# Reordering the first attention layer's per-batch schedule: score rounds, value matmuls, context loads and router calls interleaved more finely

A Trainium2 kernel in Tile, reviewed for correctness before it was run.

## The reference

~~~python
import numpy as np
import jax
import jax.numpy as jnp
def _softmax(x, axis=-1):
    return jax.nn.softmax(x, axis=axis)
def _gelu(x):
    return jax.nn.gelu(x, approximate=True)
def _silu(x):
    return jax.nn.silu(x)
def _sigmoid(x):
    return jax.nn.sigmoid(x)
def _layernorm(x, axis=-1, eps=1e-05):
    m = jnp.mean(x, axis=axis, keepdims=True)
    v = jnp.var(x, axis=axis, keepdims=True)
    return (x - m) / jnp.sqrt(v + eps)
def _scatter_add(tgt, idx, src, axis=0):
    return tgt.at[idx].add(src)
def _segment_sum(src, seg, n):
    return jax.ops.segment_sum(src, seg, n)
kernel_name = 'mk_xattn_ffn_d2_seqx_r8_ca89b7'
def setup_inputs(seed: int=0):
    np.random.seed(seed)
    _w = jnp.asarray
    def _rec_inputs():
        import jax
        import jax.numpy as jnp
        _rk = jax.random.key(seed)
        x = 7.22e-05 + 1 * jax.random.normal(jax.random.fold_in(_rk, 1), (64, 128, 128), jnp.float32)
        _lenS = 128 - jax.random.randint(jax.random.fold_in(_rk, 7), (64,), 0, max(1, 128 // 4) + 1, jnp.int32)
        _lenS2 = 120 - jax.random.randint(jax.random.fold_in(_rk, 8), (64,), 0, max(1, 120 // 4) + 1, jnp.int32)
        fside_BxSxS_0 = 4.13588e-05 + 0.999923 * jax.random.normal(jax.random.fold_in(_rk, 11), (64, 128, 128), jnp.float32)
        _ctx_1024P = jax.random.normal(jax.random.fold_in(_rk, 12), (64, 16, 128), jnp.float32)
        _ctx_1024c = jax.random.dirichlet(jax.random.fold_in(_rk, 512), 0.3 * jnp.ones((16,), jnp.float32), (64, 120))
        _ctx_1024t = jnp.einsum('bsk,bkd->bsd', _ctx_1024c, _ctx_1024P)
        _ctx_1024t = _ctx_1024t * jax.lax.rsqrt(jnp.mean(jnp.square(_ctx_1024t)) + 1e-12) * 0.953939
        ctx_1024 = -0.000761806 + 0.999296 * (_ctx_1024t + 0.3 * jax.random.normal(jax.random.fold_in(_rk, 612), (64, 120, 128), jnp.float32))
        return (x, fside_BxSxS_0, ctx_1024)
    x, fside_BxSxS_0, ctx_1024 = _rec_inputs()
    def _L0_xattn_setup():
        import jax, jax.numpy as jnp
        import numpy as np
        DIM = 128
        HEADS = 16
        HEAD_DIM = DIM // HEADS
        B, N1, N2, SLOTS = (8, 128, 128, 64)
        key = jax.random.key(seed)
        ks = jax.random.split(key, 12)
        s = 1.0 / np.sqrt(DIM)
        return {'x1': jax.random.normal(ks[0], (B, N1, DIM), dtype=jnp.float32), 'x2': jax.random.normal(ks[1], (B, N2, DIM), dtype=jnp.float32), 'memory_k': jax.random.normal(ks[2], (B, SLOTS, DIM), dtype=jnp.float32), 'memory_v': jax.random.normal(ks[3], (B, SLOTS, DIM), dtype=jnp.float32), 'Wq': jax.random.normal(ks[4], (DIM, DIM), dtype=jnp.float32) * s, 'bq': jnp.zeros((DIM,), dtype=jnp.float32), 'Wk': jax.random.normal(ks[5], (DIM, DIM), dtype=jnp.float32) * s, 'bk': jnp.zeros((DIM,), dtype=jnp.float32), 'Wv': jax.random.normal(ks[6], (DIM, DIM), dtype=jnp.float32) * s, 'bv': jnp.zeros((DIM,), dtype=jnp.float32), 'Wp': jax.random.normal(ks[7], (DIM, DIM), dtype=jnp.float32) * s, 'bp': jnp.zeros((DIM,), dtype=jnp.float32)}
    _L0_xattn_all = _L0_xattn_setup()
    _L0_xattn_in = {k: v for k, v in _L0_xattn_all.items() if k in ('Wq', 'bq', 'Wk', 'bk', 'Wv', 'bv', 'Wp', 'bp')}
    del _L0_xattn_all
    def _L0_ffn_setup():
        import jax, jax.numpy as jnp
        import numpy as np
        TOP_K = 2
        key = jax.random.key(seed)
        k1, k2, k3, k4 = jax.random.split(key, 4)
        B, S, H, F, E = (2, 256, 128, 352, 8)
        hidden_states = jax.random.normal(k1, (B, S, H), dtype=jnp.float32)
        wqkv = jax.random.normal(k2, (3 * E, H), dtype=jnp.float32) * 0.02
        w1 = jax.random.normal(k3, (E, 2 * F, H), dtype=jnp.float32) * 0.02
        w2 = jax.random.normal(k4, (E, H, F), dtype=jnp.float32) * 0.02
        return {'hidden_states': hidden_states, 'wqkv': wqkv, 'w1': w1, 'w2': w2}
    _L0_ffn_all = _L0_ffn_setup()
    _L0_ffn_in = {k: v for k, v in _L0_ffn_all.items() if k in ('wqkv', 'w1', 'w2')}
    del _L0_ffn_all
    def _L1_xattn_setup():
        import jax, jax.numpy as jnp
        import numpy as np
        D_MODEL = 128
        NUM_HEADS = 16
        def _split_heads(x, num_heads):
            B, S, D = x.shape
            return x.reshape(B, S, num_heads, D // num_heads).transpose(0, 2, 1, 3)
        key = jax.random.key(seed)
        ks = jax.random.split(key, 11)
        B, S, D = (2, 256, D_MODEL)
        s = 1.0 / np.sqrt(D)
        return {'queries': jax.random.normal(ks[0], (B, S, D), jnp.float32), 'keys': jax.random.normal(ks[1], (B, S, D), jnp.float32), 'values': jax.random.normal(ks[2], (B, S, D), jnp.float32), 'W_q': jax.random.normal(ks[3], (D, D), jnp.float32) * s, 'b_q': jnp.zeros((D,), jnp.float32), 'W_k': jax.random.normal(ks[4], (D, D), jnp.float32) * s, 'b_k': jnp.zeros((D,), jnp.float32), 'W_v': jax.random.normal(ks[5], (D, D), jnp.float32) * s, 'b_v': jnp.zeros((D,), jnp.float32), 'W_o': jax.random.normal(ks[6], (D, D), jnp.float32) * s, 'b_o': jnp.zeros((D,), jnp.float32)}
    _L1_xattn_all = _L1_xattn_setup()
    _L1_xattn_in = {k: v for k, v in _L1_xattn_all.items() if k in ('W_q', 'b_q', 'W_k', 'b_k', 'W_v', 'b_v', 'W_o', 'b_o')}
    del _L1_xattn_all
    def _L1_ffn_setup():
        import jax, jax.numpy as jnp
        import numpy as np
        E = 8
        K = 2
        R = 64
        ALPHA = 128.0
        SCALING = ALPHA / R
        key = jax.random.key(seed)
        k0, k1, k2, k3 = jax.random.split(key, 4)
        B, S, D = (4, 512, 128)
        x = jax.random.normal(k0, (B, S, D), jnp.float32)
        Wg = jax.random.normal(k1, (E, D), jnp.float32) * 0.02
        bg = jnp.zeros((E,), jnp.float32)
        W1 = jax.random.normal(k2, (E, R, D), jnp.float32) * (1.0 / np.sqrt(D))
        W2 = jax.random.normal(k3, (E, D, R), jnp.float32) * 0.02
        return {'x': x, 'Wg': Wg, 'bg': bg, 'W1': W1, 'W2': W2}
    _L1_ffn_all = _L1_ffn_setup()
    _L1_ffn_in = {k: v for k, v in _L1_ffn_all.items() if k in ('Wg', 'bg', 'W1', 'W2')}
    del _L1_ffn_all
    return {'x': x, 'fside_BxSxS_0': fside_BxSxS_0, 'ctx_1024': ctx_1024, 'L0_xattn_Wq': _L0_xattn_in['Wq'], 'L0_xattn_bq': _L0_xattn_in['bq'], 'L0_xattn_Wk': _L0_xattn_in['Wk'], 'L0_xattn_bk': _L0_xattn_in['bk'], 'L0_xattn_Wv': _L0_xattn_in['Wv'], 'L0_xattn_bv': _L0_xattn_in['bv'], 'L0_xattn_Wp': _L0_xattn_in['Wp'], 'L0_xattn_bp': _L0_xattn_in['bp'], 'L0_ffn_wqkv': _L0_ffn_in['wqkv'], 'L0_ffn_w1': _L0_ffn_in['w1'], 'L0_ffn_w2': _L0_ffn_in['w2'], 'L1_xattn_W_q': _L1_xattn_in['W_q'], 'L1_xattn_b_q': _L1_xattn_in['b_q'], 'L1_xattn_W_k': _L1_xattn_in['W_k'], 'L1_xattn_b_k': _L1_xattn_in['b_k'], 'L1_xattn_W_v': _L1_xattn_in['W_v'], 'L1_xattn_b_v': _L1_xattn_in['b_v'], 'L1_xattn_W_o': _L1_xattn_in['W_o'], 'L1_xattn_b_o': _L1_xattn_in['b_o'], 'L1_ffn_Wg': _L1_ffn_in['Wg'], 'L1_ffn_bg': _L1_ffn_in['bg'], 'L1_ffn_W1': _L1_ffn_in['W1'], 'L1_ffn_W2': _L1_ffn_in['W2']}
def reference(x, fside_BxSxS_0, ctx_1024, L0_xattn_Wq, L0_xattn_bq, L0_xattn_Wk, L0_xattn_bk, L0_xattn_Wv, L0_xattn_bv, L0_xattn_Wp, L0_xattn_bp, L0_ffn_wqkv, L0_ffn_w1, L0_ffn_w2, L1_xattn_W_q, L1_xattn_b_q, L1_xattn_W_k, L1_xattn_b_k, L1_xattn_W_v, L1_xattn_b_v, L1_xattn_W_o, L1_xattn_b_o, L1_ffn_Wg, L1_ffn_bg, L1_ffn_W1, L1_ffn_W2):
    import jax
    import jax.numpy as jnp
    def _L0_xattn_ref(x1, x2, memory_k, memory_v, Wq, bq, Wk, bk, Wv, bv, Wp, bp):
        import jax, jax.numpy as jnp
        import numpy as np
        DIM = 128
        HEADS = 16
        HEAD_DIM = DIM // HEADS
        B, N1, N2, SLOTS = (8, 128, 128, 64)
        Bn, Nq, C = x1.shape
        H, D = (HEADS, HEAD_DIM)
        scale = D ** (-0.5)
        q = (x1 @ Wq + bq).reshape(Bn, Nq, H, D).transpose(0, 2, 1, 3)
        k = x2 @ Wk + bk
        v = x2 @ Wv + bv
        k = jnp.concatenate([k, memory_k], axis=1)
        v = jnp.concatenate([v, memory_v], axis=1)
        Nkv = k.shape[1]
        k = k.reshape(Bn, Nkv, H, D).transpose(0, 2, 1, 3)
        v = v.reshape(Bn, Nkv, H, D).transpose(0, 2, 1, 3)
        attn = jnp.einsum('bhqd,bhkd->bhqk', q, k) * scale
        attn = jax.nn.softmax(attn, axis=-1)
        out = jnp.einsum('bhqk,bhkd->bhqd', attn, v)
        out = out.transpose(0, 2, 1, 3).reshape(Bn, Nq, C)
        return out @ Wp + bp
    def _L0_ffn_ref(hidden_states, wqkv, w1, w2):
        import jax, jax.numpy as jnp
        import numpy as np
        TOP_K = 2
        b, s, h = hidden_states.shape
        E = w1.shape[0]
        mixed = hidden_states @ wqkv.T
        q, k, v = jnp.split(mixed, 3, axis=-1)
        q = q.astype(jnp.float32)
        k = k.astype(jnp.float32)
        v = v.astype(jnp.float32)
        attn = jax.nn.softmax(q[..., :, None] * k[..., None, :], axis=-1)
        logits = jnp.einsum('bsej,bsj->bse', attn, v).reshape(-1, E)
        top_logits, idx = jax.lax.top_k(logits, TOP_K)
        scores = jax.nn.softmax(top_logits.astype(jnp.float32), axis=-1).astype(hidden_states.dtype)
        N = b * s
        x = hidden_states.reshape(N, h)
        token_ids = jnp.repeat(jnp.arange(N), TOP_K)
        expert_ids = idx.reshape(-1)
        x_rep = x[token_ids]
        out = jnp.zeros_like(x_rep)
        for e in range(E):
            h1 = x_rep @ w1[e].T
            a, g = jnp.split(h1, 2, axis=-1)
            he = jax.nn.silu(a) * g @ w2[e].T
            out = out + jnp.where((expert_ids == e)[:, None], he, jnp.zeros((), out.dtype))
        out = out * scores.reshape(-1, 1)
        combined = out.reshape(N, TOP_K, h).sum(axis=1)
        return combined.reshape(b, s, h)
    def _L1_xattn_ref(queries, keys, values, W_q, b_q, W_k, b_k, W_v, b_v, W_o, b_o):
        import jax, jax.numpy as jnp
        import numpy as np
        D_MODEL = 128
        NUM_HEADS = 16
        def _split_heads(x, num_heads):
            B, S, D = x.shape
            return x.reshape(B, S, num_heads, D // num_heads).transpose(0, 2, 1, 3)
        H = NUM_HEADS
        Q = _split_heads(queries @ W_q.T + b_q, H)
        K = _split_heads(keys @ W_k.T + b_k, H)
        V = _split_heads(values @ W_v.T + b_v, H)
        d = Q.shape[-1]
        scores = jnp.einsum('bhqd,bhkd->bhqk', Q, K) / jnp.sqrt(jnp.asarray(d, Q.dtype))
        attn = jax.nn.softmax(scores, axis=-1)
        out = jnp.einsum('bhqk,bhkd->bhqd', attn, V)
        B, _, S, _ = out.shape
        out = out.transpose(0, 2, 1, 3).reshape(B, S, -1)
        return out @ W_o.T + b_o
    def _L1_ffn_ref(x, Wg, bg, W1, W2):
        import jax, jax.numpy as jnp
        import numpy as np
        E = 8
        K = 2
        R = 64
        ALPHA = 128.0
        SCALING = ALPHA / R
        orig_shape = x.shape
        D = orig_shape[-1]
        xf = x.reshape(-1, D)
        logits = xf @ Wg.T + bg
        top_gates, top_idx = jax.lax.top_k(logits, K)
        top_gates = jax.nn.softmax(top_gates, axis=-1)
        h = jax.nn.gelu(jnp.einsum('nd,erd->enr', xf, W1), approximate=False)
        eout = SCALING * jnp.einsum('enr,edr->ned', h, W2)
        sel = jnp.take_along_axis(eout, top_idx[:, :, None], axis=1)
        out = jnp.sum(top_gates[:, :, None] * sel, axis=1)
        return out.reshape(orig_shape)
    x = x + _L0_xattn_ref(_layernorm(x, axis=-1), fside_BxSxS_0, ctx_1024, ctx_1024, L0_xattn_Wq, L0_xattn_bq, L0_xattn_Wk, L0_xattn_bk, L0_xattn_Wv, L0_xattn_bv, L0_xattn_Wp, L0_xattn_bp)
    x = x + _L0_ffn_ref(_layernorm(x, axis=-1), L0_ffn_wqkv, L0_ffn_w1, L0_ffn_w2)
    x = x + _L1_xattn_ref(_layernorm(x, axis=-1), ctx_1024, ctx_1024, L1_xattn_W_q, L1_xattn_b_q, L1_xattn_W_k, L1_xattn_b_k, L1_xattn_W_v, L1_xattn_b_v, L1_xattn_W_o, L1_xattn_b_o)
    x = x + _L1_ffn_ref(_layernorm(x, axis=-1), L1_ffn_Wg, L1_ffn_bg, L1_ffn_W1, L1_ffn_W2)
    return x
_drawn_inputs = setup_inputs
def setup_inputs(seed=0):
    import zlib
    import numpy as np
    out = dict(_drawn_inputs(seed))
    spreads = {'L0_xattn_bq': (0.0, 0.282),
     'L0_xattn_bk': (0.0, 0.433),
     'L0_xattn_bv': (0.0, 0.1),
     'L0_xattn_bp': (0.0, 0.1),
     'L1_xattn_b_q': (0.0, 0.324),
     'L1_xattn_b_k': (0.0, 0.8),
     'L1_xattn_b_v': (0.0, 0.1),
     'L1_xattn_b_o': (0.0, 0.1),
     'L1_ffn_bg': (0.0, 0.1)}
    factors = {'L0_ffn_wqkv': 6.669, 'L0_ffn_w1': 6.176, 'L0_ffn_w2': 5.792}
    for name, (base, spread) in spreads.items():
        noise = np.random.default_rng([zlib.crc32(name.encode()), seed]).standard_normal(out[name].shape)
        drawn = base * np.exp(spread * noise) if base else spread * noise
        out[name] = jnp.asarray(drawn.astype(out[name].dtype))
    for name, factor in factors.items():
        out[name] = (out[name] * factor).astype(out[name].dtype)
    return out
~~~

## The kernel before

This version passed the check below.

Parts that the change does not touch are left out, as marked.

~~~python
from contextlib import ExitStack
import concourse.bass as bass
import concourse.tile as tile
from concourse import mybir
from concourse.masks import make_identity
from concourse._compat import with_exitstack
F32 = mybir.dt.float32
I32 = mybir.dt.int32
AF = mybir.ActivationFunctionType
ALU = mybir.AluOpType
AX = mybir.AxisListType
PSUM = bass.MemoryType.PSUM
ET = mybir.EngineType
ORDERED = {ET.PE, ET.Activation, ET.DVE, ET.Pool}
B = 64
GB = 4
NG = B // GB
S = 128
D = 128
H = 16
HD = 8
NV = 2
NS = 4
KF = 128
KC = 120
E = 8
ROW = D + E
F = 352
NF = 3
TT = 256
CAP = B * S + TT
NTL = (2 * B * S + E * (TT - 1)) // TT
GA = 10
NA = (2 * GA * GB * S - E * (TT - 1)) // TT
R = 64
EPS = 1e-5
SCALE = HD ** -0.5
BIG = 3.0e38
@with_exitstack
def transformer_kernel(ctx, tc, a, out):
    nc = tc.nc
    const = ctx.enter_context(tc.tile_pool(name="const", bufs=1))
    resid = ctx.enter_context(tc.tile_pool(name="resid", bufs=1))
    xg = []
    for g in range(NG):
        t = resid.tile([S, GB, D], F32, name=f"x_{g}", tag=f"x_{g}")
# ... lines 47 to 54 left out
    ident = const.tile([128, 128], F32, name="ident")
    make_identity(nc, ident)
    power = const.tile([128, 1], F32, name="power")
    nc.vector.memset(power, -0.5)
    def load_const(name, shape, src):
        t = const.tile(shape, F32, name=f"c_{name}", tag=f"c_{name}")
# ... lines 61 to 73 left out
    stat = ctx.enter_context(tc.tile_pool(name="stat", bufs=4))
    rows = ctx.enter_context(tc.tile_pool(name="rows", bufs=2))
    class Norm:
        def __init__(self, n):
            self.mv = const.tile([S, B, 2], F32, name=f"mv_{n}", tag=f"mv_{n}")
            self.rstd = const.tile([S, B], F32, name=f"rstd_{n}", tag=f"rstd_{n}")
            self.n = n
            self.halves = {}
        def stats(self, b):
            if self.n < 2:
                if b % GB == 0:
                    self.halves[b // GB] = stat.tile(
# ... lines 86 to 89 left out
            st = stat.tile([S, 6], F32, name="st", tag="st")
            nc.vector.bn_stats(st, xg[b // GB][:, b % GB, :])
            nc.vector.bn_aggr(self.mv[:, b, :], st)
        def alone(self, b0, b1, xn):
            for b in range(b0, b1):
                st = stat.tile([S, 6], F32, name="st", tag="st")
# ... lines 96 to 105 left out
        def put_together(self, g):
# ... lines 107 to 109 left out
            d = stat.tile([S, 2, GB], F32, name="d", tag="d")
# ... lines 111 to 131 left out
        def normed(self, g, pool=rows, bufs=2, width=D, xn=None, js=range(GB)):
            if xn is None:
                xn = pool.tile([S, GB, width], F32, name="xn", tag="xn", bufs=bufs)
# ... lines 135 to 146 left out
    keep = ctx.enter_context(tc.tile_pool(name="keep", bufs=1))
    K2, VS, NM = [], [], []
    for s in range(2):
        k = keep.tile([128, NV, GB, KF + KC], F32, name=f"k2_{s}", tag=f"k2_{s}")
        K2.append(k)
        v = keep.tile([KF, GB, H // 2, 2, 32], F32, name=f"v_{s}", tag=f"v_{s}")
        VS.append([v])
        m = keep.tile([S, 2, 128], F32, name=f"nm_{s}", tag=f"nm_{s}")
# ... lines 155 to 185 left out
    def attention(layer, w, norm, first, aside):
# ... lines 187 to 190 left out
        with ExitStack() as es:
            work = es.enter_context(tc.tile_pool(name=f"work{layer}", bufs=2))
            banks = es.enter_context(tc.tile_pool(name=f"banks{layer}", bufs=8, space=PSUM))
            k2 = [t[:, :, :, :nk] for t in K2]
            vs = [[cv[0][:n0]] for cv in VS]
            if first:
                for s in range(2):
                    v = work.tile([128, GB, H // 2, 2, 32], F32, name="vc", tag="vc")
# ... lines 199 to 202 left out
            def loads(g):
                n = KF if first else KC
                t = work.tile([D, GB, n], F32, name="kvT", tag="kvT")
# ... lines 206 to 221 left out
            def mtile():
                return banks.tile([128, 512], F32, name="bank", tag="bank")
            def prep_x(g):
                xnT = work.tile([D, GB * S], F32, name="xnT", tag="xnT", bufs=1)
                norm.turned(normed.pop(g), mtile(), xnT)
                xnTs[g] = xnT
                q4s[g] = work.tile([128, GB, NS, S], F32, name="q4", tag="q4", bufs=3 if first else 2)
                if not first:
                    qfs[g] = work.tile([128, GB, S], F32, name="qf", tag="qf")
# ... lines 231 to 249 left out
            def prep_heads(g):
                k4s[g] = work.tile([128, NS, GB, KC], F32, name="k4", tag="k4")
# ... lines 252 to 257 left out
            def prep_batch(j):
                if j == 0:
                    xnT = work.tile([D, GB * S], F32, name="xnT", tag="xnT", bufs=1)
                    xnTs[0] = xnT
                    q4s[0] = work.tile([128, GB, NS, S], F32, name="q4", tag="q4", bufs=3)
                made = aside.normed(j)
                cols = slice(j * S, (j + 1) * S)
                pt = mtile()
# ... lines 266 to 281 left out
                        elif (j, half) == (0, 1):
                            prep_x(1)
                        elif j == 1:
                            prep_q(1, half)
                            if half:
                                prep_heads(1)
                    elif g < NG:
                        pieces = (
                            (), (lambda: prep_k(g), lambda: prep_heads(g)),
                            (lambda: prep_v(g), lambda: prep_x(g)),
                            (lambda: prep_q(g, 0), lambda: prep_q(g, 1)),
                        )[j]
                        if half < len(pieces):
                            pieces[half]()
                    return
                if half == 0 and it < GB - 1:
                    prep_batch(it + 1)
                if (it, half) == (0, 1):
                    prep_v(0)
                    norm_of(1)
                if (it, half) == (1, 1):
                    biased(0)
                if (it, half) == (2, 1):
                    prep_x(1)
                if (it, half) == (3, 0):
                    prep_q(1, 0)
                    prep_q(1, 1)
                if (j, half) == (3, 1):
                    if g + 1 < NG:
                        prep_x(g + 1)
                elif g >= NG:
                    return
                elif j == 0 and it:
                    prep_q(g, half)
                elif (j, half) == (2, 0):
                    prep_v(g)
                elif (j, half) == (2, 1):
                    prep_k(g)
            def max_bank(b, ra, v):
                g, j = divmod(b, GB)
                r = slice(32 * ra, 32 * ra + 32)
                slots = range(2 * v, 2 * v + 2) if first else range(NS)
                pa = mtile()[:, : len(slots) * nk].rearrange("q (s k) -> q s k", k=nk)
                def mm(u, s):
                    nc.tensor.matmul(
                        pa[:, u, :], lhsT=q4s[g][r, j, s, :], rhs=k2[g % 2][r, s // 2, j, :],
                        start=True, stop=True,
                    )
                half = len(slots) // 2
                parts = [
                    lambda p=p: [mm(u, s) for u, s in enumerate(slots) if u // half == p]
                    for p in range(2)
                ]
                if not first:
                    parts = [
                        lambda: nc.tensor.matmul(
                            pa, lhsT=qfs[g][r, j, :], rhs=k4s[g][r, :, j, :], start=True, stop=True
                        ),
                        lambda: None,
                    ]
                def reduce():
                    nc.vector.tensor_reduce(
                        nm[b % 2].rearrange("q i (a s) -> q a i s", s=16)[
                            :, 2 * ra + v : 2 * ra + v + len(slots) // 2, :, 0
                        ],
                        pa.rearrange("q (v i) k -> q v i k", i=2), AX.X, ALU.max, negate=True,
                    )
                return parts, reduce
            def score_bank(b, ra, c):
                g, j = divmod(b, GB)
                k0, n = chunks[c]
                r = slice(32 * ra, 32 * ra + 32)
                pb = mtile()
                def mm(v):
                    nc.tensor.matmul(
                        pb[:n, v * 256 : (v + 1) * 256],
                        lhsT=k2[g % 2][r, v, j, k0 : k0 + n],
                        rhs=q4s[g][r, j, 2 * v : 2 * v + 2, :].rearrange("p s q -> p (s q)"),
                        start=True, stop=True,
                    )
                def exp():
                    nc.scalar.activation(ps_[b][:n, c, ra, :], pb[:n], AF.Exp, scale=SCALE)
                return [lambda: mm(0), lambda: mm(1)], exp
            def round_(ba, bc, rnd):
                one, two = ((0, 2), (1, 3)) if rnd % 2 == 0 else ((1, 3), (0, 2))
                left = [max_bank(ba, ra, rnd // 2) for ra in one] if ba is not None else []
                right = [score_bank(bc, ra, rnd // 2) for ra in two] if bc is not None else []
                banks = [x for pair in zip(left, right) for x in pair] if left and right else left + right
                for u in range(2):
                    for parts, _ in banks:
                        parts[u]()
                for _, after_ in banks:
                    after_()
            def shift(b):
                g, j = divmod(b, GB)
                pm = mtile()[:, : 2 * S]
                for i in range(2):
                    nc.tensor.transpose(pm[:, i * S : (i + 1) * S], nm[b % 2][:, i, :], ident)
                for v in range(NV):
                    q = q4s[g][:, j, 2 * v : 2 * v + 2, :].rearrange("p i q -> p (i q)")
                    nc.vector.scalar_tensor_tensor(
                        q, pm, smask[:, v : v + 1], q, ALU.mult, ALU.add
                    )
            def values(b, v):
                g, j = divmod(b, GB)
                if v == 0:
                    pavs[b] = mtile()
                pav = pavs[b]
                p = ps_[b]
                for i in range(2):
                    for c, (_, n) in enumerate(chunks):
                        for ra in range(4):
                            nc.tensor.matmul(
                                pav[32 * ra : 32 * ra + 32, v * S : (v + 1) * S],
                                lhsT=vs[g % 2][c][:, j, 4 * v + ra, i, :],
                                rhs=p[:n, c, ra, (2 * v + i) * S : (2 * v + i + 1) * S],
                                start=(i == 0 and c == 0), stop=(i == 1 and c == nc_ - 1),
                            )
            def out1(b):
                ov = rows.tile([128, NV * S], F32, name="ov", tag="ov")
                nc.scalar.copy(ov, pavs.pop(b)[:, : NV * S])
                ots[b] = ov
            def out2(b):
                ov = ots.pop(b)
                pt = mtile()
                for v in range(NV):
                    nc.tensor.transpose(pt[:, v * 128 : (v + 1) * 128], ov[:, v * S : (v + 1) * S], ident)
                pt = pt[:, : NV * 128].rearrange("q (h w) -> q h w", w=16)
                rs = stat.tile([S, H], F32, name="rs", tag="rs")
                aside.probe = rs[0:1, 0:1]
                nc.vector.reciprocal(rs, pt[:, :, HD])
                o = rows.tile([S, H, HD], F32, name="o", tag="o")
                nc.vector.tensor_tensor(
                    o, pt[:, :, 0:HD], rs.unsqueeze(2).to_broadcast([S, H, HD]), ALU.mult
                )
                pts[b] = o
            def out3(b):
                pt = mtile()
                nc.tensor.transpose(pt[:, :S], pts.pop(b).rearrange("q h d -> q (h d)"), ident)
                oT = rows.tile([D, S], F32, name="oT", tag="oT")
                nc.scalar.copy(oT, pt[:, :S])
                oTs[b] = oT
            def out4(b):
                po = mtile()
                nc.tensor.matmul(po[:, :D], lhsT=oTs.pop(b), rhs=w["wo"], start=True, stop=True)
                pos_[b] = po
            def out5(b):
                xr = xg[b // GB][:, b % GB, :]
                nc.vector.tensor_tensor(xr, xr, pos_.pop(b)[:, :D], ALU.add)
                aside.made(b)
            def norm_of(g):
                if g < NG:
                    normed[g] = norm.normed(g)
                    biased(g)
            def biased(g):
                nc.gpsimd.tensor_tensor(
                    xg[g], xg[g], w["bo"].unsqueeze(1).to_broadcast([S, GB, D]), ALU.add
                )
            if first:
                loads(0)
                yield
                context_k(0)
                yield
                context_v(0)
                loads(1)
                yield
                prep_k(0)
                prep_batch(0)
                yield
            else:
                ps_[0] = work.tile([128, nc_, 4, 512], F32, name="p", tag="p")
                loads(1)
                for g in range(2):
                    normed[g] = READY[g]
                prep_x(0)
                prep_heads(0)
                prep_q(0, 0)
                prep_q(0, 1)
            oTs, pos_ = {}, {}
            for it in range(B + 5):
                def on(back, *steps):
                    b = it - back
                    if 0 <= b < B:
                        for f in steps:
                            f(b)
                def rounds(*which):
                    ba = it if it < B else None
                    bc = it - 2 if 0 <= it - 2 < B else None
                    for r in which:
                        if ba is not None or bc is not None:
                            round_(ba, bc, r)
                if first and it % GB == 2:
                    norm_of(it // GB + 2)
                if 2 <= it <= B + 1 and it - 2 not in ps_:
                    ps_[it - 2] = work.tile([128, nc_, 4, 512], F32, name="p", tag="p")
                if it % GB == 0 and 0 < it // GB + 1 < NG:
                    if it:
                        loads(it // GB + 1)
                vals = (lambda b: values(b, 0), lambda b: values(b, 1), out1)
                if first:
                    rounds(0, 1)
                    on(5, out4)
                    on(1, shift)
                    on(5, out5)
                    aside.ahead(it)
                    aside.call(it, mtile)
                    on(3, *vals)
                    if it % GB == 2 and it // GB + 1 < NG:
                        context(it // GB + 1)
                    prep(it, 0)
                    aside.call(it, mtile)
                    rounds(2, 3)
                    on(4, out3)
                    on(3, out2)
                    prep(it, 1)
                    aside.end(it, work, mtile)
                else:
                    on(3, *vals)
                    rounds(0, 1)
                    aside.piece(mtile)
                    prep(it, 0)
                    on(4, out3)
                    on(3, out2)
                    on(5, out4)
                    aside.call(it, mtile)
                    prep(it, 1)
                    on(1, shift)
                    on(5, out5)
                    aside.ahead(it)
                    if it > GB and it % GB == 1:
                        norm_of(it // GB + 1)
                    aside.fetch_for(it)
                    aside.call(it, mtile)
                ps_.pop(it - 3, None)
                yield
            aside.rest(mtile)
    QM = 2 * GB
    order = const.tile([128, E], F32, name="order")
    for e in range(E):
        nc.vector.memset(order[:, e : e + 1], float(E - e))
    class Router:
        def __init__(self, pool, layer, norm, nlog, wr, logits, chosen, xnT_of, parts, when=(8, 9)):
            self.rp = pool
            self.norm, self.nlog, self.wr = norm, nlog, wr
            self.when, self.layer = when, layer
            self.logits, self.chosen, self.xnT_of, self.parts = logits, chosen, xnT_of, parts
            self.lg, self.rows, self.mtile, self.t = {}, {}, None, -1
            self.done, self.last, self.probe = 0, [], None
            self.gens = [self.back(), self.front(), self.sent()]
            self.due = [0, 0, 0]
        def call(self, probe, mtile):
            self.mtile, self.probe = mtile, probe
            self.t += 1
            for k, gen in enumerate(self.gens):
                if self.due[k] <= self.t:
                    self.due[k] = next(gen, 1 << 30)
        def rest(self, mtile):
            self.mtile = mtile
            self.t = 1 << 20
            while min(self.due) < 1 << 30:
                self.call(None, mtile)
        def sent(self):
            while self.last or min(self.due[:2]) < 1 << 30:
                if self.last:
                    self.last.pop(0)(self.probe)
                yield self.t + (2 if self.t < 2 * B else 1)
        def front(self):
            for q, gs in enumerate(self.parts):
                for u, g in enumerate(gs):
                    made_at, at = self.when
                    yield 2 * (GB * g + made_at)
                    self.norm.roots(GB * g, GB * g + GB)
                    made = self.norm.normed(g, self.rp, 6, ROW)
                    yield 2 * (GB * g + at)
                    xnT = self.xnT_of(g)
                    self.norm.turned(made, self.mtile(), xnT)
                    yield 2 * (GB * g + at) + 1
                    if u == 0:
                        self.lg[q] = self.rp.tile([S, QM, 3 * E], F32, name="lg", tag="lg", bufs=2)[
                            :, :, : self.nlog
                        ]
                        self.rows[q] = []
                    self.rows[q].append(made)
                    pl = self.mtile()[:, : GB * self.nlog]
                    for j in range(GB):
                        nc.tensor.matmul(
                            pl[:, j * self.nlog : (j + 1) * self.nlog],
                            lhsT=xnT[:, j * S : (j + 1) * S], rhs=self.wr, start=True, stop=True,
                        )
                    nc.vector.tensor_copy(
                        self.lg[q][:, u * GB : u * GB + GB, :],
                        pl.rearrange("p (b l) -> p b l", b=GB),
                    )
                self.done = q + 1
        def back(self):
            for q, gs in enumerate(self.parts):
                while self.done <= q:
                    yield 0
                n = len(gs) * GB
                lg = self.lg.pop(q)[:, :n, :]
                l = []
                yield from self.logits(self, lg, n, l)
                yield from self.best(l[0], n, l)
                yield from self.chosen(self, gs[0] * GB, n, self.rows.pop(q), *l[1:])
        def tl(self, name, n, w=E):
            return self.rp.tile([S, QM, w], F32, name=name, tag=name)[:, :n, :]
        def best(self, lg, n, l):
            tl = self.tl
            def wide(x):
                return x.to_broadcast([S, n, E])
            order_b = order.unsqueeze(1).to_broadcast([S, n, E])
            def first_at(l, m, name):
                eq = tl("eq", n)
                nc.vector.tensor_tensor(eq, l, wide(m), ALU.is_equal)
                nc.vector.tensor_tensor(eq, eq, order_b, ALU.mult)
                at = tl("at", n, 1)
                nc.vector.tensor_reduce(at, eq, AX.X, ALU.max)
                one = tl(name, n)
                nc.vector.tensor_tensor(one, order_b, wide(at), ALU.is_equal)
                return one
            m1, m2 = tl("m1", n, 1), tl("m2", n, 1)
            nc.vector.tensor_reduce(m1, lg, AX.X, ALU.max)
            yield 0
            one1 = first_at(lg, m1, "one1")
            yield 0
            cap = tl("cap", n)
            nc.vector.tensor_scalar(cap, one1, -BIG, BIG / 2.0, ALU.mult, ALU.add)
            rest = tl("rest", n)
            nc.vector.tensor_tensor(rest, lg, cap, ALU.min)
            nc.vector.tensor_reduce(m2, rest, AX.X, ALU.max)
            yield 0
            one2 = first_at(rest, m2, "one2")
            yield 0
            e2 = tl("e2", n, 1)
            nc.vector.tensor_tensor(e2, m2, m1, ALU.subtract)
            nc.scalar.activation(e2, e2, AF.Exp)
            yield 0
            l += [one1, one2, e2]
        def shares(self, e2, n, of=1.0):
            s1, s2 = self.tl("s1", n, 1), self.tl("s2", n, 1)
            nc.vector.tensor_scalar(s1, e2, 1.0 / of, 1.0 / of, ALU.mult, ALU.add)
            nc.vector.reciprocal(s1, s1)
            nc.vector.tensor_tensor(s2, e2, s1, ALU.mult)
            return s1, s2
    def logits0(rt, mix, n, l):
        shape = [S, n, E, E]
        q = mix[:, :, 0:E].unsqueeze(3).to_broadcast(shape)
        k = mix[:, :, E : 2 * E].unsqueeze(2).to_broadcast(shape)
        v = mix[:, :, 2 * E : 3 * E].unsqueeze(2).to_broadcast(shape)
        p = rt.rp.tile([S, QM, E, E], F32, name="pp", tag="pp")[:, :n]
        r1, r2 = rt.tl("r1", n), rt.tl("r2", n)
        nc.gpsimd.tensor_tensor(p, q, k, ALU.mult)
        yield 0
        nc.vector.tensor_reduce(r1, p, AX.X, ALU.max)
        nc.gpsimd.tensor_tensor(p, p, r1.unsqueeze(3).to_broadcast(shape), ALU.subtract)
        yield 0
        nc.scalar.activation(p, p, AF.Exp)
        yield 0
        nc.vector.tensor_reduce(r1, p, AX.X, ALU.add)
        nc.gpsimd.tensor_tensor(p, p, v, ALU.mult)
        yield 0
        nc.vector.tensor_reduce(r2, p, AX.X, ALU.add)
        yield 0
        nc.vector.reciprocal(r1, r1)
        nc.vector.tensor_tensor(r2, r2, r1, ALU.mult)
        l.append(r2)
    def logits1(rt, lg, n, l):
        nc.vector.tensor_tensor(lg, lg, bg.unsqueeze(1).to_broadcast([S, n, E]), ALU.add)
        l.append(lg)
        yield 0
    hbm = ctx.enter_context(tc.tile_pool(name="hbm", bufs=1, space=bass.MemoryType.DRAM))
    xs = hbm.tile([E * CAP, ROW], F32, name="xs", tag="xs")
    ys = hbm.tile([NTL * TT, D], F32, name="ys", tag="ys")
    place = ctx.enter_context(tc.tile_pool(name="place", bufs=1))
    at = place.tile([S, B, 2], I32, name="at", tag="at")
    posns = place.tile([S, 2, B], F32, name="posns", tag="posns")
    chosen = place.tile([S, 2, B, E], F32, name="chosen", tag="chosen")
    spacer = place.tile([1, 1], F32, name="spacer", tag="spacer")
    zero = place.tile([S, 2, ROW], F32, name="zero", tag="zero")
    nc.vector.memset(zero, 0.0)
    filled = []
    DEEP = 4
    scatters, spare = [], []
    def scatter(probe, j, k, xn):
        if probe is None:
            nc.gpsimd.memset(spacer, 0.0)
        else:
            nc.gpsimd.tensor_copy(spacer, probe)
        s = nc.gpsimd.indirect_dma_start(
            xs, bass.IndirectOffsetOnAxis(at[:, j, k : k + 1], 0), xn, None
        )
        if scatters:
            tc.declare_no_dep(
                s.ins, group="scatters", keep=[scatters[-DEEP].ins] if len(scatters) >= DEEP else [],
                reason="rows of their own",
            )
        tc.add_to_no_dep_group("scatters", s.ins)
        scatters.append(s)
    def dispatch(rt, q0, n, made, one1, one2, e2):
        m = rt.tl("m", n)
        nc.vector.tensor_tensor(m, one1, one2, ALU.add)
        two = [rt.tl(f"share{k}", n) for k in range(2)]
        for k, (one, share) in enumerate(zip((one1, one2), rt.shares(e2, n))):
            nc.gpsimd.tensor_copy(chosen[:, k, q0 : q0 + n, :], one)
            nc.gpsimd.tensor_tensor(two[k], one, share.to_broadcast([S, n, E]), ALU.mult)
        for u, xn in enumerate(made):
            part = slice(u * GB, u * GB + GB)
            nc.gpsimd.tensor_tensor(xn[:, :, D:], two[0][:, part, :], two[1][:, part, :], ALU.add)
        yield 0
        pm = rt.mtile()[:, : 2 * n * E].rearrange("p (u q e) -> p u q e", u=2, e=E)
        for u, w in enumerate((upper, ones)):
            nc.tensor.matmul(
# ... lines 694 to 696 left out
        counts = rt.rp.tile([S, 2, E, QM], F32, name="counts", tag="counts")[:, :, :, :n]
        nc.vector.tensor_copy(counts, pm.rearrange("p u q e -> p u e q"))
        yield 0
        sums = rt.rp.tile([S, 1 + E * QM], F32, name="sums", tag="sums")[:, : 1 + E * n]
        nc.vector.memset(sums[:, 0:1], 0.0)
        flat = rt.rp.tile([S, E * QM], F32, name="flat", tag="flat")[:, : E * n]
# ... lines 703 to 708 left out
        start = rt.rp.tile([S, E], F32, name="start", tag="start")
        nc.vector.tensor_tensor(start, filled[-1] if filled else first_row, low[:, :, 0], ALU.subtract)
        after = place.tile([S, E], F32, name=f"filled_{q0}", tag=f"filled_{q0}")
# ... lines 712 to 714 left out
        row = rt.rp.tile([S, E, QM], F32, name="row", tag="row")[:, :, :n]
# ... lines 716 to 725 left out
    rp = ctx.enter_context(tc.tile_pool(name="route", bufs=1))
    until_tiles = ctx.enter_context(ExitStack())
    lists_ = until_tiles.enter_context(tc.tile_pool(name="lists", bufs=1))
    back = place.tile([S, B, 2], I32, name="back", tag="back")
    def small(name, shape, dt=F32):
        return lists_.tile(shape, dt, name=name, tag=name)
    TILES = {}
    U = CAP // TT
    ROUND = 1.5 * 2**23
    row_number = lists_.tile([128, 1], F32, name="row_number", tag="row_number")
# ... lines 736 to 884 left out
    SLOTS = 5
    READY = []
    def tile_stage(work, mtile):
# ... lines 888 to 890 left out
        def slot(t):
            if t % SLOTS < 3:
                s = work.tile([128, GB, NS, S], F32, name="q4", tag="q4", bufs=3)
                return s.rearrange("p b s q -> p (b s q)")
            s = work.tile([128, GB, H // 2, 2, 32], F32, name="vc", tag="vc")
# ... lines 896 to 934 left out
        def hidden(t):
            w, xT = w_of[t], xT_of.pop(t)
            p = work.tile([128, 2, 4, 512], F32, name="p", tag="p").rearrange("p c a n -> p (c a n)")
# ... lines 938 to 967 left out
        def first_results(t):
# ... lines 969 to 971 left out
            if step == 0:
                y = work.tile([D, GB, KF], F32, name="kvT", tag="kvT")
# ... lines 974 to 1004 left out
        def between(t):
            rt = aside0.router
            if min(rt.due) < 1 << 30:
                for _ in range(2):
                    rt.call(probes[-1], mtile)
            elif zeros_left and "top" in TILES:
                zeros(zeros_left.pop(0))
# ... lines 1012 to 1017 left out
            if t == NA:
                kvT = work.tile([D, GB, KF], F32, name="kvT", tag="kvT")
# ... lines 1020 to 1054 left out
    class Aside0(Ahead):
# ... lines 1056 to 1059 left out
        def xnT_of(self, g):
            return self.router.rp.tile([D, GB * S], F32, name="xnT", tag="xnT", bufs=1)
# ... lines 1062 to 1065 left out
        def begin(self):
            self.xn = rows.tile([S, GB, D], F32, name="xn", tag="xn", bufs=2)
# ... lines 1068 to 1071 left out
        def made(self, b):
            norms[1].stats(b)
        def call(self, it, mtile):
            self.router.call(self.probe, mtile)
            next(self.steps, None)
        def end(self, it, work, mtile):
# ... lines 1078 to 1089 left out
    wr0 = const.tile([D, 3 * E], F32, name="c_wqkvT", tag="c_wqkvT")
# ... lines 1091 to 1132 left out
    class Aside1:
        def __init__(self, pool):
            self.pool, self.got, self.b = pool, {}, 2 * GB
            self.xnTs, self.gates, self.ready = {}, [], []
            for k in range(2):
                t = pool.tile([S, QM, 32], F32, name=f"gates_{k}", tag=f"gates_{k}")
# ... lines 1139 to 1145 left out
        def fetch(self, n):
            for b in range(self.b, min(self.b + n, B)):
                if b % 2 == 0:
                    self.got[b // 2] = self.pool.tile([S, 2, 2, D], F32, name="yb", tag="yb", bufs=4)
# ... lines 1150 to 1173 left out
        def xnT_of(self, g):
            self.xnTs[g] = self.pool.tile([D, GB * S], F32, name="xnT", tag="xnT", bufs=3)
# ... lines 1176 to 1185 left out
        def experts(self):
            for g in range(NG):
# ... lines 1188 to 1193 left out
                gT = self.pool.tile([128, S], F32, name="gT", tag="gT", bufs=1)
                nc.scalar.copy(gT, pt)
                xnT = self.xnTs.pop(g)
                hT = self.pool.tile([128, 4, GB * S], F32, name="h1", tag="h1", bufs=1)
# ... lines 1198 to 1215 left out
                for j0 in range(0, GB, 2):
# ... lines 1217 to 1229 left out
                    yield
        def call(self, it, mtile):
            self.router.call(None, mtile)
        def piece(self, mtile):
            self.mtile = mtile
            next(self.work, None)
        def rest(self, mtile):
            self.mtile = mtile
            while next(self.work, self) is not self:
                for _ in range(3):
                    self.router.call(None, mtile)
    with ExitStack() as es:
        aside1 = Aside1(es.enter_context(tc.tile_pool(name="yb", bufs=1)))
# ... lines 1243 to 1245 left out
def _laid_out(inp):
    import numpy as np
    A = {k: np.asarray(v) for k, v in inp.items()}
# ... lines 1249 to 1309 left out
def kernel(**inputs):
# ... lines 1311 to 1314 left out
    for name, v in _laid_out(inputs).items():
        arrays[f"in_{name}"] = v
        args[name] = nc.dram_tensor(
            f"in_{name}", v.shape, mybir.dt.from_np(v.dtype), kind="ExternalInput"
        ).ap()
    out = nc.dram_tensor("out_x", (B, S, D), F32, kind="ExternalOutput").ap()
# ... lines 1321 to 1325 left out
~~~

## The change

The first attention layer's loop issues its work in larger blocks: two score rounds, both value passes, then two more rounds. The change splits these blocks so that each round of max and score matmuls is followed by other work. The reductions and exponentials of one round then have time to drain before the next round needs PSUM banks. The set of steps per trip stays the same, and so does the number of `aside.call` invocations.

~~~diff
--- before.py
+++ after.py
@@ -478,20 +478,23 @@
                     if it:
                         loads(it // GB + 1)
                 vals = (lambda b: values(b, 0), lambda b: values(b, 1), out1)
                 if first:
-                    rounds(0, 1)
+                    rounds(0)
                     on(5, out4)
                     on(1, shift)
                     on(5, out5)
                     aside.ahead(it)
                     aside.call(it, mtile)
-                    on(3, *vals)
+                    rounds(1)
+                    on(3, vals[0])
                     if it % GB == 2 and it // GB + 1 < NG:
                         context(it // GB + 1)
+                    aside.call(it, mtile)
+                    rounds(2)
+                    on(3, *vals[1:])
                     prep(it, 0)
-                    aside.call(it, mtile)
-                    rounds(2, 3)
+                    rounds(3)
                     on(4, out3)
                     on(3, out2)
                     prep(it, 1)
                     aside.end(it, work, mtile)
~~~

## The check

The check is the build for the chip, then a run in the instruction-level simulator with its race detector on. The run must end, and the outputs must be finite and agree with the reference within bounds. The ways it can end:

A. it passes
B. a data race: two accesses to the same memory (SBUF, PSUM or DRAM) that nothing orders, a PSUM bank conflict among them
C. a semaphore race: a wait that different increments can meet, or an increment or clear that is not ordered with a wait and can change what the wait sees
D. deadlock or hang: instructions wait on each other for ever, whether the build finds the cycle, the simulator stops, or the run times out
E. NaN or inf turns up in an output or on the way
F. wrong values: finite, but they differ from the reference by more than the check allows
G. a read of memory that was never written or still holds another tile's data, or an access out of bounds
H. the build refuses the kernel: no space, an operand or instruction that the hardware rules do not allow, or a check of the builder such as low-precision accumulation
I. the chip stops the program with an error

## The review, before the run

The new order for trip `it` in the first layer is: round 0, `out4`/`shift`/`out5`, call, round 1, `values(it-3, 0)`, `context`, call, round 2, `values(it-3, 1)`, `out1`, `prep(it,0)`, round 3. Tile derives dependencies from program order. Any reuse of a persistent buffer is therefore only as correct as that order.

**Value buffers `vs` (least trusted).** There are two sets, indexed `g % 2`. The context part is one of the two `vc` tiles made before the loop, so a new group overwrites the group two before it.
- `context(it // GB + 1)` runs at `it = 4m+2` and fills set `(m+1) % 2`.
- In the same trip, `on(3, ...)` handles batch `4m-1`, the last batch of group `m-1`. It reads `lhsT=vs[g % 2][c][:, j, 4 * v + ra, i, :]` from set `(m-1) % 2`, which is the same set.
- The old code finished `on(3, *vals)`, both `v` passes, before calling `context`. The new code runs `on(3, vals[0])`, then `context`, then `on(3, *vals[1:])`.
- Worked case, `it = 6`: `values(3, 0)` reads set 0 with group 0's context. `context(2)` then overwrites set 0. `values(3, 1)` reads slot `j = 3`, which now holds batch 11's context values.

The body of `context` is not shown. The prologue's `context_k(0)` and `context_v(0)`, and no other visible in-loop refill of the context values, imply that it writes both halves.

Tile orders the overwrite after the first pass and the second pass after the overwrite. This is therefore no race, no hang and no uninitialised read; it is a well-ordered read of the wrong group.

The pattern repeats for m = 1..14, so batches 3, 7, ..., 55 get wrong values in the eight heads of `v = 1`. The weights `p` still belong to the right batch. The denominator column should be the same constant in every group, so results stay finite. About half of the 248 keys are context, with values near unit scale. The error is far above rounding, and it also feeds the layernorm and the top-2 routing.

**Same hazard for `K2`.** The last score read of group `m-1` is `bc = 4m-1` at `it = 4m+1`. Context keys written at `4m+2` are safe. `prep_k` runs at half 1, and its place relative to the rounds is unchanged.

**`prep_v` at half 0.** If `g` there is `it // GB + 1`, as `prep_q(1, ...)` at trip 3 suggests, it overwrites the projected part of the same set. `prep(it, 0)` still follows `on(3, *vals[1:])`, so this part is safe.

**PSUM bank `pavs[b]`.** It is now held across `context`, one `aside.call` and round 2. Round 2 takes four banks, making five of eight, plus the short-lived router banks. Their consumers do not depend on `out1`, so no cycle is visible. As the PSUM page of the Trainium skill states, a starting matmul clears written bits for its bank and quadrants. The `v = 1` start still comes after the `v = 0` group is complete, and its columns are disjoint.

**`shift` and `nm`.** `shift(it-1)` reads `nm[(it-1) % 2]`, while rounds of `it` write `nm[it % 2]`. All max rounds of `it` finish before `shift(it)` in the next trip. Scores of `it-2` follow `shift(it-2)`. Safe.

**`ps_`.** Two buffers serve batches `it-2` and `it-3`. `values(it-3, 1)` still runs before `ps_.pop(it - 3, None)`. Safe.

**Router and probe.** There are still two calls per trip, so `t` advances as before. `out5` precedes the first call, so `roots` sees complete stats. `aside.probe` is set in `out2`, after both calls, as before. Safe.

**`prep_batch` and `q4`.** They are still issued before the next trip's max rounds; three `q4` buffers suffice.

Shapes, dtypes and operands are unchanged.

Chances: A 6%, B 1%, C 1%, D 5%, E 1%, F 83%, G 2%, H 1%, I 0%.

Forecast: F.

## The result

The version gave wrong values.

~~~text
output 0 (64, 128, 128): relative error 3.446e-01 (under 2e-2 is asked for); farthest at (27, 58, 10): -5.391781330108643 for 7.6076273918151855
~~~

## The repair

A later version passed the same check. Against the failing version:

~~~diff
--- before.py
+++ after.py
@@ -481,23 +481,23 @@
                 if first:
                     rounds(0)
                     on(5, out4)
                     on(1, shift)
                     on(5, out5)
                     aside.ahead(it)
                     aside.call(it, mtile)
                     rounds(1)
                     on(3, vals[0])
-                    if it % GB == 2 and it // GB + 1 < NG:
-                        context(it // GB + 1)
                     aside.call(it, mtile)
                     rounds(2)
                     on(3, *vals[1:])
+                    if it % GB == 2 and it // GB + 1 < NG:
+                        context(it // GB + 1)
                     prep(it, 0)
                     rounds(3)
                     on(4, out3)
                     on(3, out2)
                     prep(it, 1)
                     aside.end(it, work, mtile)
                 else:
                     on(3, *vals)
                     rounds(0, 1)
~~~

## Which parts matter

Each of these was run through the same check:

- only the part of the repair at lines 490 to 491 (from `if it % GB == 2 and it // GB + 1 < NG:`) of the failing version: was refused by the build ("  line 1322, in kernel: with tile.TileContext(nc) as tc:")
- only the part of the repair at lines 495 to 495 (from `prep(it, 0)`) of the failing version: gave wrong values, as before

## Why

The fault is the place of `context(it // GB + 1)` between the two value passes of one batch. The failing version runs `on(3, vals[0])`, then `context`, then `aside.call`, `rounds(2)` and `on(3, *vals[1:])`.

Value operands live in two sets, chosen by `lhsT=vs[g % 2][c][:, j, 4 * v + ra, i, :]`. At a trip `it = 4m + 2`, `on(3, ...)` handles batch `4m - 1`. That is slot `j = 3`, the last batch of group `m - 1`. In the same trip `context` prepares group `m + 1`. Groups `m - 1` and `m + 1` have the same parity, so they share one set.

In the version that passed, `on(3, *vals)` had issued both passes before `context` refilled the set. In the failing version only the `v = 0` pass comes first. The `v = 1` pass, which covers the other eight heads, multiplies batch `4m - 1`'s weights by group `m + 1`'s context values.

Dependencies follow program order. The second pass is therefore correctly ordered after the overwrite, and the check finds no race, only wrong numbers.

The condition `it // GB + 1 < NG` allows m up to 14. At m = 0 there is no batch -1. The batches hit are 3, 7, ..., 55, fourteen in all.

The message fits this count. The farthest element is at (27, 58, 10), and 27 = 4·7 − 1. At trip 30, `values(27, 0)` reads set 6 % 2 = 0. `context(8)` refills set 8 % 2 = 0, and `values(27, 1)` then reads batch 35's context.

The repair removes the early call and puts the same call after `on(3, *vals[1:])`. That restores the order of the passing version on the point that matters: both reads of the old group come before the refill. This is a cure, because the read of the wrong group no longer exists.

The move also carries `context` past the second `aside.call` and `rounds(2)`. Neither is likely to be the cause. In the passing version `context` already stood before the second `aside.call` and before `rounds(2, 3)`. Of the steps the repair crosses, only `values(b, 1)` and `out1` stood before `context` in that version.

The runs of parts agree. Adding the later call while keeping the early one still gave wrong values, since the early refill still lands between the passes. Deleting the early call alone leaves no `context` call in the loop as printed, and the build refused that. Both parts are one move, and no line of the repair is unrelated to it.

Several points stay open. The build's printed text names only `with tile.TileContext(nc) as tc:`, so why it refused the first part is not settled. The body of `context` is left out above. That it rewrites the context half of `vs` is inferred from its name, the prologue's `context_k(0)` and `context_v(0)`, and the result. The error of 3.446e-01 is not split between the attention itself and any tokens routed to other experts. No per-batch error is shown beyond the one element.

## On a chip

It would harm a chip in the same way. The instructions themselves put the overwrite before the second read, so the chip should compute wrong values too, and nothing seen here would make it raise an error. This rests on the code and the simulator's result; no run on a chip is shown.

## The review in hindsight

The review was right. The deciding step was to put trip numbers on both sides: at `it = 4m+2` the batch being read belongs to group `m-1`, and `context` fills group `m+1`, "which is the same set". Comparing the old and new positions of `context` against the two halves of `vals` then gave the fault. The review's list of batches 3, 7, ..., 55 contains 27, the batch of the farthest element.

It also judged the kind of failure correctly. An overwrite that is ordered in the program gives a well-ordered read of the wrong group, with no race and no uninitialised data. It said openly that the body of `context` was not shown and that the overwrite was inferred. No real flaw shows in its main argument.

## What to carry to other kernels

When one block of reads is split in a software pipeline, list every refill that used to come after the whole block and check that it still comes after the last part. For buffers indexed by `g % 2`, compute the group being read and the group being written in the same trip; equal parity means their order carries the correctness. Automatic dependency tracking keeps the order that the code states, so a refill placed too early can give finite wrong values and no race report.
